# A change to a kernel

A Trainium2 kernel in raw Bass. Each change is traced through the code before it is run; then its result is given, and at the end why.

## The inputs

From the reference program:

~~~python
kernel_name = 'mk_adj_resnorm_d4_adj_r2_1140b7'
~~~

The reference program's inputs, by name, type and shape:

~~~text
x: float32 [64, 128, 128]
adj: float32 [128, 128]
L0_gnn_W: float32 [128, 384]
L1_gnn_W: float32 [3, 128, 128]
L1_gnn_bias: float32 [128]
L2_gnn_W1: float32 [256, 128]
L2_gnn_b1: float32 [256]
L2_gnn_g1: float32 [256]
L2_gnn_be1: float32 [256]
L2_gnn_W2: float32 [128, 256]
L2_gnn_b2: float32 [128]
L2_gnn_g2: float32 [128]
L2_gnn_be2: float32 [128]
L3_gnn_Wg0: float32 [128, 128]
L3_gnn_bg0: float32 [128]
L3_gnn_Wg1: float32 [128, 128]
L3_gnn_bg1: float32 [128]
L3_gnn_Wih: float32 [4, 512, 128]
L3_gnn_Whh: float32 [4, 512, 128]
L3_gnn_bih: float32 [4, 512]
L3_gnn_bhh: float32 [4, 512]
~~~

## The kernel

This version passes the check below. Parts that the changes do not touch are left out, as marked.

~~~python
from contextlib import ExitStack
import concourse.bass as bass
from concourse import mybir
F32 = mybir.dt.float32
F32R = mybir.dt.float32r
ALU = mybir.AluOpType
ACT = mybir.ActivationFunctionType
AX_X = mybir.AxisListType.X
B, N, D = 64, 128, 128
HEADS = 4
HD = D // HEADS
VW = HD + 2
GB = 4
G = B // GB
T = GB * N
TOKENS = B * N
HID = 2
STEPS = 4
GATES = 4
# ... lines 20 to 24 left out
def ds(start, size):
    return bass.ds(start, size)
def need(eng, sem, value):
    if isinstance(value, int) and value <= 0:
        return
    eng.wait_ge(sem, value)
class Turn:
    def __init__(self, m, c, peeled):
        self.m, self.c, self.peeled = m, c, peeled
    def group(self, lag):
        return self.m * 2 + (self.c - lag)
    def half(self, lag):
        return self.m + (self.c - lag) // 2
    def par(self, lag):
        return (self.c - lag) % 2
    def has(self, lag, count=G):
        return not self.peeled or 0 <= self.c - lag < count
def turns(eng, body, first, steady, steady_end, last):
    for c in range(first, steady):
        body(Turn(0, c, True))
    with eng.Fori(0, (steady_end - steady) // 2) as m:
        for u in range(2):
            body(Turn(m, steady + u, False))
    for c in range(steady_end, last):
        body(Turn(0, c, True))
def build(nc, io):
    with ExitStack() as ctx:
        def sb(name, shape, dt=F32, side=None, scope=ctx):
            return scope.enter_context(nc.sbuf_tensor(name, shape, dt, side=side))
        def sem(name):
            return ctx.enter_context(nc.semaphore(name))
        bank = [ctx.enter_context(nc.psum_tensor(f"bank{i}", [128, 512], F32)) for i in range(8)]
# ... lines 57 to 65 left out
        wg = sb("wg", [D, 2, D])
        adj = sb("adj", [N, N], side="right", scope=early)
        adjt = sb("adjt", [N, N])
# ... lines 69 to 73 left out
        row_bias = sb("row_bias", [128, 3, D])
        ident = sb("ident", [128, 128])
        ones_row = sb("ones_row", [1, 128])
        eps_wide = sb("eps_wide", [128, 2 * GB])
        neg_half_wide = sb("neg_half_wide", [128, 2 * GB])
        eps_tile, neg_half = eps_wide[:, 0:GB], neg_half_wide[:, 0:GB]
        zero_wide = sb("zero_wide", [128, 2 * GB])
        bn_tmp = sb("bn_tmp", [128, HID + 1])
        idle_words = sb("idle_words", [128, 8])
# ... lines 83 to 91 left out
        xres = sb("xres", [N, B, D])
# ... lines 93 to 114 left out
        with nc.Block() as block:
            @block.sync
            def _(sp):
                sp.dma_start(adj[:], io["adj"]).then_inc(adj_loaded, 16)
                sp.dma_start(adjt[:], io["adjt"]).then_inc(adj_loaded, 16)
                for tile, name in ((wqkv, "wqkv"), (w_l1, "w_l1"), (rows, "rows"), (w1t, "w1t"), (w2t, "w2t"),
                                   (wg, "wg"), (stage, "lstm_w"), (bn1p, "bn1p"), (bn2p, "bn2p"),
                                   (lstm_b, "lstm_b")):
                    sp.dma_start(tile[:], io[name]).then_inc(weights_loaded, 16)
            @block.gpsimd
            def _(pool):
                pool.memset(ident[:], 0.0).then_inc(pool_setup, 1)
                pool.memset(ones_row[:], 1.0).then_inc(pool_setup, 1)
                pool.memset(neg_half_wide[:], -0.5).then_inc(pool_setup, 1)
                pool.memset(eps_wide[:], EPS).then_inc(pool_setup, 1)
                pool.memset(zero_wide[:], 0.0).then_inc(pool_setup, 1)
                pool.wait_ge(pool_setup, 5)
                pool.affine_select(out=ident[:], in_=ident[:], compare_op=ALU.not_equal, fill=1.0, base=0,
                                   pattern=[[-1, N]], channel_multiplier=1).then_inc(pool_setup, 1)
                pool.wait_ge(adj_loaded, 32)
                pool.affine_select(out=adj_split_t[:, 0, :], in_=adjt[:], compare_op=ALU.is_equal, fill=0.0,
                                   base=0, pattern=[[-1, N]], channel_multiplier=1).then_inc(pool_setup, 1)
                pool.affine_select(out=adj_split_t[:, 1, :], in_=adjt[:], compare_op=ALU.is_gt, fill=0.0,
                                   base=0, pattern=[[-1, N]], channel_multiplier=1).then_inc(pool_setup, 1)
                pool.affine_select(out=adj_split_t[:, 2, :], in_=adjt[:], compare_op=ALU.is_gt, fill=0.0,
                                   base=0, pattern=[[1, N]], channel_multiplier=-1).then_inc(pool_setup, 1)
                pool.wait_ge(dve_setup, 8)
                pool.tensor_tensor(degs[:, 5:6], degs[:, 4:5], neg_half[:, 0:1], ALU.pow).then_inc(pool_setup, 1)
            @block.vector
            def _(dve):
# ... lines 145 to 168 left out
            def _(pe):
                pe.wait_ge(dve_setup, 9)
                pe.wait_ge(pool_setup, 6)
                pe.transpose(bank[0][:, 0:N], anorm[:], ident[:]).then_inc(pe_setup, 1)
                pe.wait_ge(weights_loaded, 16 * WEIGHT_LOADS)
                pe.matmul(bank[1][:, 0:3 * D], ones_row[:], rows[:].rearrange("p a d -> p (a d)"),
                          start=True, stop=True).then_inc(pe_setup, 1)
        P, A, L, Y, H = -1, 0, 1, 2, 3
# ... lines 177 to 198 left out
        xt_ld = [sem(f"xt_ld{i}") for i in range(2)]
        xg_ld = [sem(f"xg_ld{i}") for i in range(2)]
        qh_ld = [sem(f"qh_ld{i}") for i in range(2)]
        bufs_set = sem("bufs_set")
        q_mm, k_mm, v_mm = sem("q_mm"), sem("k_mm"), sem("v_mm")
        q_out, k_out, v_out = sem("q_out"), sem("k_out"), sem("v_out")
        score_mm, score_max, exp_done = sem("score_mm"), sem("score_max"), sem("exp_done")
        pt_mm, pt_out = sem("pt_mm"), sem("pt_out")
        av_mm, av_recip, av_out = sem("av_mm"), sem("av_recip"), sem("av_out")
        s0_done, st0, mv0, ve0, rs0, x1_done, x1b_done = (
            sem("s0_done"), sem("st0"), sem("mv0"), sem("ve0"), sem("rs0"), sem("x1_done"), sem("x1b_done"))
        y_mm, y_out, z_mm = sem("y_mm"), sem("y_out"), sem("z_mm")
        s1_done, st1, mv1, ve1, rs1, x2_done, x2_kept = (
            sem("s1_done"), sem("st1"), sem("mv1"), sem("ve1"), sem("rs1"), sem("x2_done"), sem("x2_kept"))
        g_mm, g_out, h_mm, h_out, h_stat = sem("g_mm"), sem("g_out"), sem("h_mm"), sem("h_out"), sem("h_stat")
        R0, R1, S0, S1, PTB, OB, YB, ZB = bank
        with nc.Block() as block:
            @block.sync
            def _(sp):
                def load_xt(par, group):
                    sp.dma_start(xt_in[:, par, :], io["xt"][:, ds(group * T, T)]).then_inc(xt_ld[par], 16)
                def load_xg(par, group):
                    sp.dma_start(xg[:, par, :], io["x"][:, ds(group * T, T)]).then_inc(xg_ld[par], 16)
                for g in range(2):
                    load_xt(g, g)
                    load_xg(g, g)
                sp.wait_ge(bufs_set, 2)
                def turn(t):
                    if t.has(P):
                        sp.wait_ge(bufs_set, 2)
                        need(sp, q_out, t.group(P) + 1)
                        need(sp, score_mm, (t.group(P) - 1) * GB)
                        for h in range(HEADS):
                            sp.dma_start(q_head[HD * h:HD * (h + 1), t.par(P), h, :],
                                         q_all[HD * h:HD * (h + 1), :]).then_inc(qh_ld[t.par(P)], 16)
                        if not t.peeled or t.c - P + 2 < G:
                            need(sp, v_mm, t.group(P) + 1)
                            load_xt(t.par(P), t.group(P) + 2)
                    if t.has(L) and (not t.peeled or t.c - L + 2 < G):
                        need(sp, s0_done, t.group(L) + 1)
                        load_xg(t.par(L), t.group(L) + 2)
                turns(sp, turn, -1, 3, G - 3, G + 1)
            @block.tensor
            def _(pe):
                pe.wait_ge(weights_loaded, 16 * WEIGHT_LOADS)
                def turn(t):
                    for j in range(GB):
                        s = t.group(A) * GB + j
                        if t.has(A):
# ... lines 248 to 252 left out
                            for h in range(HEADS):
                                mm = pe.matmul(out[:, h * N:(h + 1) * N], q_head[:, t.par(A), h, j * N:(j + 1) * N],
                                               k_t[:, t.par(A), j * N:(j + 1) * N], start=True, stop=True)
                            mm.then_inc(score_mm, 1)
# ... lines 257 to 264 left out
                        if t.has(lag):
                            need(pe, exp_done, s)
                            need(pe, pt_out, s - 1)
                            for h in range(HEADS):
                                mm = pe.transpose(PTB[:, h * N:(h + 1) * N],
                                                  probs[:, (j + 1) % 2, h * N:(h + 1) * N], ident[:])
                            mm.then_inc(pt_mm, 1)
                        if t.has(P):
# ... lines 273 to 284 left out
                            if j == 2:
                                need(pe, q_out, t.group(P) + 1)
                                for b in range(GB):
                                    mm = pe.matmul(R0[:, b * D:(b + 1) * D], xt_in[:, par, b * N:(b + 1) * N],
                                                   wqkv[:, 2 * D:3 * D], start=True, stop=True)
                                mm.then_inc(v_mm, 1)
                        lag = A if j >= 2 else L
                        if t.has(lag):
# ... lines 293 to 296 left out
                            for h in range(HEADS):
                                mm = pe.matmul(OB[:, h * VW:(h + 1) * VW], probs_t[:, j % 2, h * N:(h + 1) * N],
                                               v_one[:, t.par(lag), vb, h * VW:(h + 1) * VW], start=True, stop=True)
                            mm.then_inc(av_mm, 1)
                        if t.has(H) and j == 2:
# ... lines 302 to 305 left out
                            for b in range(GB):
                                mm = pe.matmul(R1[:, b * N:(b + 1) * N], x2[:, b * D:(b + 1) * D],
                                               ahat_t[:], start=True, stop=True)
                            mm.then_inc(g_mm, 1)
# ... lines 310 to 317 left out
                        if t.has(Y):
# ... lines 319 to 321 left out
                            for k in range(3):
                                mm = pe.matmul(ZB[:, j * D:(j + 1) * D], agg3[:, j % 2, k * N:(k + 1) * N],
                                               w_l1[:, k, :], start=(k == 0), stop=(k == 2))
                            mm.then_inc(z_mm, 1)
                turns(pe, turn, -1, 4, G - 2, G + 3)
            @block.scalar
            def _(act):
                def turn(t):
                    for j in range(GB):
# ... lines 331 to 340 left out
                        if t.has(A):
                            need(act, score_max, s + 1)
                            need(act, pt_mm, s - 1)
                            for h in range(HEADS):
                                e = act.activation(probs[:, j % 2, h * N:(h + 1) * N],
                                                   scores[:, j % 2, h * N:(h + 1) * N], ACT.Exp,
                                                   bias=neg_max[:, j % 2, h:h + 1], scale=-1.0)
# ... lines 348 to 352 left out
                        if t.has(H) and j == 3:
                            for k, src in enumerate((R0, R1)):
                                need(act, h_mm, t.group(H) * HID + k + 1)
                                act.activation(wide[k][:, ds(t.group(H) * T, T)], src[:], ACT.Identity,
                                               bias=bn1p[:, 0, k:k + 1]).then_inc(h_out, 1)
                turns(act, turn, -1, 4, G - 2, G + 3)
            @block.vector
            def _(dve):
# ... lines 361 to 365 left out
                def ln_stats(i, src, stat_sem, mv_sem, group):
                    for b in range(GB):
                        dve.bn_stats(ln_st[:, i, b, :], src[:, b * D:(b + 1) * D]).then_inc(stat_sem, 1)
                    need(dve, stat_sem, (group + 1) * GB)
                    carry_waits(GB + i)
                    for b in range(GB):
                        dve.bn_aggr(ln_mv[:, i, b, :], ln_st[:, i, b, :]).then_inc(mv_sem, 1)
                def ln_apply(i, src, dst, done):
# ... lines 374 to 376 left out
                    op.then_inc(done, 1)
                def turn(t):
                    for j in range(GB):
                        s = t.group(A) * GB + j
                        if t.has(A):
# ... lines 382 to 384 left out
                            for h in range(HEADS):
                                cols = slice(h * N, (h + 1) * N)
# ... lines 387 to 405 left out
                        if t.has(lag):
# ... lines 407 to 413 left out
                            dve.tensor_tensor(
                                attn[:, t.par(lag), b * D:(b + 1) * D].rearrange("p (h v) -> p h v", v=HD),
                                o[:, :, 0:HD], recip.unsqueeze(2).broadcast_to([N, HEADS, HD]),
                                ALU.mult).then_inc(av_out, 1)
                        if t.has(H) and j == 0:
                            need(dve, z_mm, (t.group(H) + 1) * GB)
                            need(dve, x1b_done, t.group(H) + 1)
                            dve.tensor_tensor(s1, ZB[:], x1b[:, t.par(H), :], ALU.add).then_inc(s1_done, 1)
# ... lines 422 to 437 left out
                        if t.has(H) and j == 3:
                            for k in range(HID):
                                need(dve, h_out, t.group(H) * HID + k + 1)
                                dve.bn_stats(bn_stats1[:, k, ds(t.group(H), 1), :].rearrange("p a s -> p (a s)"),
                                             wide[k][:, ds(t.group(H) * T, T)]).then_inc(h_stat, 1)
                turns(dve, turn, -1, 4, G - 2, G + 3)
            @block.gpsimd
            def _(pool):
                def rstd(i, mv_sem, eps_sem, done, group):
                    need(pool, mv_sem, (group + 1) * GB)
                    pool.tensor_tensor(ln_rs[:, i, :], ln_mv[:, i, :, 1], eps_tile, ALU.add).then_inc(eps_sem, 1)
                    need(pool, eps_sem, group + 1)
                    pool.tensor_tensor(ln_rs[:, i, :], ln_rs[:, i, :], neg_half, ALU.pow).then_inc(done, 1)
                def turn(t):
# ... lines 452 to 454 left out
                    if t.has(L):
                        need(pool, av_out, (t.group(L) + 1) * GB)
                        need(pool, xg_ld[t.par(L)], (t.half(L) + 1) * 16)
                        need(pool, x1_done, t.group(L))
                        pool.tensor_tensor(s0, attn[:, t.par(L), :], xg[:, t.par(L), :], ALU.add).then_inc(s0_done, 1)
                    if t.has(H):
                        need(pool, x2_done, t.group(H) + 1)
                        pool.tensor_copy(xres[:, ds(t.group(H) * GB, GB), :].rearrange("p b d -> p (b d)"),
                                         x2).then_inc(x2_kept, 1)
                    if t.has(L):
                        rstd(0, mv0, ve0, rs0, t.group(L))
                        need(pool, x1_done, t.group(L) + 1)
                        need(pool, s1_done, t.group(L) - 1)
                        pool.tensor_tensor(x1b[:, t.par(L), :].rearrange("p (b d) -> p b d", d=D),
                                           x1[:, t.par(L), :].rearrange("p (b d) -> p b d", d=D),
                                           row_bias[:, 0:1, :].broadcast_to([N, GB, D]),
                                           ALU.add).then_inc(x1b_done, 1)
                turns(pool, turn, 0, 4, G, G + 3)
        work_a.close()
        wih_hi, wih_lo, whh_hi, whh_lo = (
            sb(n, [D, STEPS, GATES * D], F32R) for n in ("wih_hi", "wih_lo", "whh_hi", "whh_lo"))
        work_b = ctx.enter_context(ExitStack())
        work = sb("work_b", [128, WORK_B], side="right", scope=work_b)
        spot[0] = 0
        hid = carve(2, HID, T)
        bn_pool, bn_dve, w_split = sem("bn_pool"), sem("bn_dve"), sem("w_split")
        relu_done, mlp_mm, y2_out, y2_stat = sem("relu_done"), sem("mlp_mm"), sem("y2_out"), sem("y2_stat")
        def bn_finish_dve(dve, slot, stats, gain, offset, dve_at, pool_at):
            f = bn_fin[:, slot, :]
            dve.bn_aggr(f[:, 0:2], stats).then_inc(bn_dve, 1)
            dve.wait_ge(bn_pool, pool_at + 2)
            dve.tensor_tensor(f[:, 4:5], f[:, 3:4], gain, ALU.mult).then_inc(bn_dve, 1)
            dve.wait_ge(bn_dve, dve_at + 2)
            dve.scalar_tensor_tensor(bn_tmp[:, slot:slot + 1], f[:, 0:1], -1.0, f[:, 4:5],
                                     ALU.mult, ALU.mult).then_inc(bn_dve, 1)
            dve.wait_ge(bn_dve, dve_at + 3)
            dve.tensor_tensor(f[:, 5:6], bn_tmp[:, slot:slot + 1], offset, ALU.add).then_inc(bn_dve, 1)
        def bn_finish_pool(pool, slot, dve_at, pool_at):
            f = bn_fin[:, slot, :]
            pool.wait_ge(bn_dve, dve_at + 1)
            pool.tensor_tensor(f[:, 2:3], f[:, 1:2], eps_tile[:, 0:1], ALU.add).then_inc(bn_pool, 1)
            pool.wait_ge(bn_pool, pool_at + 1)
            pool.tensor_tensor(f[:, 3:4], f[:, 2:3], neg_half[:, 0:1], ALU.pow).then_inc(bn_pool, 1)
        with nc.Block() as block:
            @block.vector
            def _(dve):
                for k in range(HID):
                    bn_finish_dve(dve, k, bn_stats1[:, k, :, :].rearrange("p g s -> p (g s)"),
                                  bn1p[:, 1, k:k + 1], bn1p[:, 2, k:k + 1], 4 * k, 2 * k)
                def turn(t):
                    g = t.group(0)
                    cols = ds(g * T, T)
                    need(dve, mlp_mm, g + 1)
                    dve.tensor_scalar(wide0[:, cols], bank[t.par(0)][:], bn2p[:, 0:1], None, ALU.add) \
                       .then_inc(y2_out, 1)
                    need(dve, y2_out, g + 1)
                    dve.bn_stats(bn_stats2[:, ds(g, 1), :].rearrange("p a s -> p (a s)"), wide0[:, cols]) \
                       .then_inc(y2_stat, 1)
                turns(dve, turn, 0, 2, G, G)
            @block.gpsimd
            def _(pool):
                for k in range(HID):
                    bn_finish_pool(pool, k, 4 * k, 2 * k)
                for n, (hi, lo) in enumerate(((wih_hi, wih_lo), (whh_hi, whh_lo))):
                    raw = stage[:, n * STEPS * GATES * D:(n + 1) * STEPS * GATES * D]
                    pool.tensor_copy(hi[:].rearrange("k s g -> k (s g)"), raw).then_inc(w_split, 1)
                    pool.wait_ge(w_split, 2 * n + 1)
                    pool.tensor_tensor(lo[:].rearrange("k s g -> k (s g)"), raw,
                                       hi[:].rearrange("k s g -> k (s g)").bitcast(F32),
                                       ALU.subtract).then_inc(w_split, 1)
            @block.scalar
            def _(act):
                act.wait_ge(bn_dve, 4 * HID)
                def turn(t):
                    g = t.group(0)
                    need(act, mlp_mm, g - 1)
                    for k in range(HID):
                        act.activation(hid[:, t.par(0), k, :], wide[k][:, ds(g * T, T)], ACT.Relu,
                                       bias=bn_fin[:, k, 5:6], scale=bn_fin[:, k, 4:5]).then_inc(relu_done, 1)
                turns(act, turn, 0, 2, G, G)
            @block.tensor
            def _(pe):
                def turn(t):
                    g = t.group(0)
                    need(pe, y2_out, g - 1)
                    for k in range(HID):
                        need(pe, relu_done, g * HID + k + 1)
                        mm = pe.matmul(bank[t.par(0)][:], w2t[:, k, :], hid[:, t.par(0), k, :],
                                       start=(k == 0), stop=(k == HID - 1))
                    mm.then_inc(mlp_mm, 1)
                turns(pe, turn, 0, 2, G, G)
        work_b.close()
        early.close()
        st_hi, st_lo = sb("st_hi", [D, TOKENS], F32R), sb("st_lo", [D, TOKENS], F32R)
        work_c = ctx.enter_context(ExitStack())
        work = sb("work_c", [128, WORK_C], side="right", scope=work_c)
        spot[0] = 0
        y_bn = carve(2, T)
        s2 = carve(2, T)
        x3 = carve(2, T)
        x3_t = carve(T)
        u0 = carve(T)
        v0 = carve(T)
        u1 = carve(T)
        v1 = carve(T)
        ln2_st = carve(2, GB, 6)
        ln2_mv = carve(2, GB, 2)
# ... lines 562 to 568 stand in the diff
        x3_kept = [sem(f"x3_kept{i}") for i in range(2)]
        xt_mm, xt_out = sem("xt_mm"), sem("xt_out")
# ... lines 571 to 583 stand in the diff
                        else:
                            mm = pe.matmul(out[:, cols], lhs[:, cols], rhs, start=True, stop=True)
                    mm.then_inc(done, 1)
                def turn(t):
# ... lines 588 to 615 stand in the diff
                if not t.peeled or t.c - 1 >= 2:
                    need(eng, x3_kept[t.par(1)], t.half(1) * 16)
            ON_ACT = 2
            @block.scalar
            def _(act):
                act.wait_ge(bn_dve, 4 * (HID + 1))
# ... lines 622 to 633 stand in the diff
                                       bias=bn_fin[:, HID, 5:6], scale=bn_fin[:, HID, 4:5]).then_inc(ybn_done, 1)
                    if t.has(1):
                        need(act, sh2, t.group(1) + 1)
                        x3_free(act, t)
                        p = t.par(1)
                        for b in range(GB - ON_ACT, GB):
                            op = act.activation(x3[:, p, b * D:(b + 1) * D], s2[:, p, b * D:(b + 1) * D],
# ... lines 641 to 651 stand in the diff
                              4 * HID, 2 * HID)
                def turn(t):
                    p = t.par(0)
                    if t.has(0):
                        g = t.group(0)
                        need(dve, bt_mm, g + 1)
                        need(dve, x3_act, g - 1)
# ... lines 659 to 668 stand in the diff
                        dve.tensor_tensor(by_batch(u0), by_batch(U0[:]), row_bias[:, 1:2, :].broadcast_to([N, GB, D]),
                                          ALU.add).then_inc(u0_out, 1)
                    if t.has(1):
                        q = t.par(1)
                        need(dve, rs2, t.group(1) + 1)
                        x3_free(dve, t)
                        for b in range(GB - ON_ACT):
                            op = dve.tensor_scalar(x3[:, q, b * D:(b + 1) * D], s2[:, q, b * D:(b + 1) * D],
                                                   ln2_mv[:, q, b, 0:1], ln2_rs[:, q, b:b + 1], ALU.subtract, ALU.mult)
                        op.then_inc(x3_dve, 1)
                    if t.has(0):
                        need(dve, s2_done, t.group(0) + 1)
                        for b in range(GB):
                            dve.bn_stats(ln2_st[:, p, b, :], s2[:, p, b * D:(b + 1) * D]).then_inc(st2, 1)
                        need(dve, st2, (t.group(0) + 1) * GB)
                        need(dve, sh2, t.group(0) - 1)
                        dve.memset(idle_words[:, p:p + 1], 0.0)
                        for b in range(GB):
                            dve.bn_aggr(ln2_mv[:, p, b, :], ln2_st[:, p, b, :]).then_inc(mv2, 1)
                turns(dve, turn, 0, 4, G, G + 3)
            @block.gpsimd
            def _(pool):
                bn_finish_pool(pool, HID, 4 * HID, 2 * HID)
                def turn(t):
                    if t.has(0):
                        g, p = t.group(0), t.par(0)
                        need(pool, mv2, (g + 1) * GB)
                        pool.tensor_tensor(ln2_ve[:, p, :], ln2_mv[:, p, :, 1], eps_tile, ALU.add).then_inc(ve2, 1)
                        need(pool, ve2, g + 1)
                        need(pool, x3_dve, g - 1)
                        need(pool, x3_act, g - 1)
                        pool.tensor_tensor(ln2_rs[:, p, :], ln2_ve[:, p, :], neg_half, ALU.pow).then_inc(rs2, 1)
                        need(pool, rs2, g + 1)
                        pool.tensor_tensor(ln2_sh[:, p, :], ln2_mv[:, p, :, 0], ln2_rs[:, p, :], ALU.mult) \
                            .then_inc(rm2, 1)
# ... lines 704 to 715 stand in the diff
                    g = t.group(0)
                    need(sp, x3_dve, g + 1)
                    need(sp, x3_act, g + 1)
                    sp.dma_start(xres[:, ds(g * GB, GB), :], by_batch(x3[:, t.par(0), :])) \
                        .then_inc(x3_kept[t.par(0)], 16)
                turns(sp, turn, 0, 2, G, G)
                for par in range(2):
                    sp.wait_ge(x3_kept[par], 16 * (G // 2))
        work_c.close()
        hidden.close()
        tiles_d = ctx.enter_context(ExitStack())
        C = 512
        I_, F_, G_, O_ = range(GATES)
        def tiles(name, shape, dt=F32, scope=tiles_d):
            return [sb(f"{name}{a}", shape, dt, side="right", scope=scope) for a in range(2)]
        mid_hi, mid_lo = tiles("mid_hi", [D, C], F32R), tiles("mid_lo", [D, C], F32R)
        act_i, act_f, act_g, act_o, cell, fc, h_new = (
            tiles(n, [D, C]) for n in ("act_i", "act_f", "act_g", "act_o", "cell", "fc", "h_new"))
        def pair(name):
            return [sem(f"{name}{a}") for a in range(2)]
        gate_mm, gate_out, cell_ops, cell_done, tanh_done, h_full, h_hi, h_lo = map(pair, (
# ... lines 737 to 774 left out
        def nodes_of(states, ps, i, a, t):
            if ps.across == 1:
                batches = states[:, ds((i * 2 + a) * (ps.nb * N), ps.nb * N)]
                return batches.rearrange("p (b n) -> p b n", n=N)[:, :, t:t + (ps.nw - 1) * ps.p + 1:ps.p]
            half, part = divmod(i * 2 + a, ps.across)
            first = part * ps.nw * ps.p + t
# ... lines 781 to 791 left out
        with nc.Block() as block:
            @block.tensor
            def _(pe):
                for ps in passes:
# ... lines 796 to 798 left out
                    def body(i):
                        if ps.p > 1:
                            prev = passes[ps.p - 2]
                            done = prev_steps(prev, ps, i)
                            for a in range(2):
                                need(pe, h_lo[a], done)
                        for t in range(ps.p):
                            for a in range(2):
# ... lines 807 to 812 left out
                                for gate in st.gates:
                                    mm = pe.matmul(out[a][gate], w[0][gate], lo, start=False, stop=st.first)
                                    if st.first:
                                        mm.then_inc(gate_mm[a], 1)
# ... lines 817 to 831 left out
            def _(act):
                tile_of = {I_: act_i, F_: act_f, G_: act_g, O_: act_o}
                def gates_of(ps, st, a):
                    for k, gate in enumerate(st.gates):
# ... lines 836 to 838 left out
                        at = (ps.p - 1) * GATES + gate
                        act.activation(tile_of[gate][a][:, 0:ps.cols], bank[4 * a + gate][:, 0:ps.cols],
                                       ACT.Tanh if gate == G_ else ACT.Sigmoid,
                                       bias=gate_bias[:, at:at + 1]).then_inc(gate_out[a], 1)
# ... lines 843 to 862 left out
            def _(dve):
# ... lines 864 to 879 left out
                def state_of(ps, st, a, i):
                    c = slice(0, ps.cols)
                    need(dve, tanh_done[a], st.n + 1)
                    dve.tensor_tensor(nodes_of(st_hi, ps, i, a, st.t) if st.last else flat(mid_hi[a], ps),
                                      flat(act_o[a], ps), flat(h_new[a], ps), ALU.mult).then_inc(h_hi[a], 1)
                    dve.tensor_tensor(h_new[a][:, c], act_o[a][:, c], h_new[a][:, c], ALU.mult) \
                       .then_inc(h_full[a], 1)
                for ps in passes:
                    def body(i):
                        for t in range(ps.p):
                            st = Step(ps, i, t)
                            if st.first:
# ... lines 892 to 900 left out
            @block.gpsimd
            def _(pool):
                for ps in passes:
                    def body(i):
                        for t in range(ps.p):
                            for a in range(2):
                                st = Step(ps, i, t)
                                hi, lo = ((nodes_of(s, ps, i, a, t) for s in (st_hi, st_lo)) if st.last else
                                          (flat(mid_hi[a], ps), flat(mid_lo[a], ps)))
                                need(pool, h_full[a], st.n + 1)
                                pool.tensor_tensor(lo, flat(h_new[a], ps), hi.bitcast(F32), ALU.subtract) \
                                    .then_inc(h_lo[a], 1)
                    rounds_of(pool, ps, body)
        tiles_d.close()
# ... lines 915 to 1006 stand in the diff
         ("bn1p", (128, 3, HID)), ("bn2p", (128, 3)), ("lstm_b", (D, 2, STEPS * GATES)))
def kernel(**inputs):
    import numpy as np
    import concourse.bacc as bacc
    from concourse.bass_utils import run_bass_kernel_spmd
    a = {k: np.asarray(v) for k, v in inputs.items()}
    cols = lambda v: v.reshape(-1, 128).T
    gates_t = lambda w: w.transpose(2, 0, 1).reshape(D, -1)
    laid = {
        "x": a["x"].transpose(1, 0, 2).reshape(N, B * D),
        "xt": a["x"].transpose(2, 0, 1).reshape(D, TOKENS),
        "adj": a["adj"], "adjt": a["adj"].T, "wqkv": a["L0_gnn_W"],
        "w_l1": a["L1_gnn_W"].transpose(1, 0, 2),
        "rows": np.stack([a["L1_gnn_bias"], a["L3_gnn_bg0"], a["L3_gnn_bg1"]])[None],
        "w1t": a["L2_gnn_W1"].T,
        "w2t": a["L2_gnn_W2"].T.reshape(HID, 128, D).transpose(1, 0, 2),
        "wg": np.stack([a["L3_gnn_Wg0"], a["L3_gnn_Wg1"]], axis=1),
        "lstm_w": np.concatenate([gates_t(a["L3_gnn_Wih"]), gates_t(a["L3_gnn_Whh"])], axis=1),
        "bn1p": np.stack([cols(a[f"L2_gnn_{n}"]) for n in ("b1", "g1", "be1")], axis=1),
        "bn2p": np.concatenate([cols(a[f"L2_gnn_{n}"]) for n in ("b2", "g2", "be2")], axis=1),
        "lstm_b": np.stack([cols(a["L3_gnn_bih"].reshape(-1)), cols(a["L3_gnn_bhh"].reshape(-1))], axis=1),
# ... lines 1028 to 1030 left out
    io = {n: nc.dram_tensor(f"in_{n}", s, F32, kind="ExternalInput").ap() for n, s in _DRAM}
    io["out"] = nc.dram_tensor("out", (N, B * D), F32, kind="ExternalOutput").ap()
# ... lines 1033 to 1035 left out
~~~

## The check

Each version is built for the chip and then run in the instruction-level simulator with its race detector on. The run must end, and the outputs must be finite and agree with the reference within bounds. A version can fail by a data race, a semaphore race, a deadlock, NaN or inf, wrong values, a read of memory that it has not written, or a refusal by the build. The simulator fills memory that was never written with NaN and refuses most reads of bytes that still belong to an earlier tile. The race detector takes semaphore waits and drains, with what follows from them, as order. Queue order serves between TensorE's matmuls and transposes, except in the row-tile case below; on another engine it does not order a compute instruction's write after an earlier compute instruction's read, whatever the distance. It also counts as data races, when nothing orders them, two engines on one PSUM bank and 32-partition quadrant, reads included; two matmuls from different row tiles of one tiling mode into one bank and quadrant; and two Pool instructions in which different Q7 cores both read or both write the same 16 partitions, the cores being counted from each operand's start partition. A wait on an engine's compute instruction covers its earlier compute instructions. Most reads of SBUF or PSUM bytes last written under another tensor's name are refused, padding included.

## Change 1, to the kernel above

~~~diff
--- before.py
+++ after.py
@@ -562,7 +562,8 @@
         ln2_ve = carve(2, GB)
         ln2_rs = carve(2, GB)
         ln2_sh = carve(2, GB)
-        BT, XT, U0, V0, U1, V1 = bank[0:6]
+        BT, XT, U0, V0, V1 = bank[0:5]
+        U1 = bank[5:7]
         ybn_done, bt_mm, s2_done, st2, mv2, ve2, rs2 = (
             sem("ybn_done"), sem("bt_mm"), sem("s2_done"), sem("st2"), sem("mv2"), sem("ve2"), sem("rs2"))
         rm2, sh2, x3_dve, x3_act = sem("rm2"), sem("sh2"), sem("x3_dve"), sem("x3_act")
@@ -571,13 +572,14 @@
         u0_mm, u0_out, v0_mm, v0_out = sem("u0_mm"), sem("u0_out"), sem("v0_mm"), sem("v0_out")
         u1_mm, u1_out, v1_mm, v1_out = sem("u1_mm"), sem("u1_out"), sem("v1_mm"), sem("v1_out")
         v1_hi, v1_lo = sem("v1_hi"), sem("v1_lo")
+        HALVES = (range(0, GB // 2), range(GB // 2, GB))
         def by_batch(a):
             return a.rearrange("p (b d) -> p b d", d=D)
         with nc.Block() as block:
             @block.tensor
             def _(pe):
-                def four(out, lhs, rhs, done):
-                    for b in range(GB):
+                def some(batches, out, lhs, rhs, done):
+                    for b in batches:
                         cols = slice(b * 128, (b + 1) * 128)
                         if rhs is None:
                             mm = pe.transpose(out[:, cols], lhs[:, cols], ident[:])
@@ -588,28 +590,30 @@
                     if t.has(3):
                         need(pe, u0_out, t.group(3) + 1)
                         need(pe, v0_out, t.group(3))
-                        four(V0, u0, adjt[:], v0_mm)
+                        some(range(GB), V0, u0, adjt[:], v0_mm)
                     if t.has(2):
                         need(pe, x3_dve, t.group(2) + 1)
                         need(pe, x3_act, t.group(2) + 1)
                         need(pe, xt_out, t.group(2))
-                        four(XT, x3[:, t.par(2), :], None, xt_mm)
+                        some(range(GB), XT, x3[:, t.par(2), :], None, xt_mm)
                     if t.has(0):
                         need(pe, ybn_done, t.group(0) + 1)
                         need(pe, s2_done, t.group(0))
-                        four(BT, y_bn[:, t.par(0), :], None, bt_mm)
+                        some(range(GB), BT, y_bn[:, t.par(0), :], None, bt_mm)
                     if t.has(3):
                         need(pe, v0_out, t.group(3) + 1)
-                        need(pe, u1_out, t.group(3))
-                        four(U1, v0, wg[:, 1, :], u1_mm)
+                        for half in range(2):
+                            need(pe, u1_out, (t.group(3) - 1) * 2 + half + 1)
+                            some(HALVES[half], U1[half], v0, wg[:, 1, :], u1_mm)
                     if t.has(2):
                         need(pe, xt_out, t.group(2) + 1)
                         need(pe, u0_out, t.group(2))
-                        four(U0, x3_t, wg[:, 0, :], u0_mm)
+                        some(range(GB), U0, x3_t, wg[:, 0, :], u0_mm)
                     if t.has(3):
-                        need(pe, u1_out, t.group(3) + 1)
                         need(pe, v1_out, t.group(3))
-                        four(V1, u1, adjt[:], v1_mm)
+                        for half in range(2):
+                            need(pe, u1_out, t.group(3) * 2 + half + 1)
+                            some(HALVES[half], V1, u1, adjt[:], v1_mm)
                 turns(pe, turn, 0, 4, G, G + 3)
             def x3_free(eng, t):
                 need(eng, xt_mm, t.group(1) - 1)
@@ -622,12 +626,15 @@
                 def turn(t):
                     if t.has(3):
                         need(act, v0_mm, t.group(3) + 1)
-                        need(act, u1_mm, t.group(3))
+                        need(act, u1_mm, t.group(3) * 2)
                         act.activation(v0, V0[:], ACT.Relu).then_inc(v0_out, 1)
                     if t.has(2):
                         need(act, xt_mm, t.group(2) + 1)
                         need(act, u0_mm, t.group(2))
                         act.copy(x3_t, XT[:]).then_inc(xt_out, 1)
+                    if t.has(4):
+                        need(act, v1_lo, t.group(4))
+                        act.activation(v1, V1[:], ACT.Relu).then_inc(v1_out, 1)
                     if t.has(-1):
                         need(act, bt_mm, t.group(-1) - 1)
                         act.activation(y_bn[:, t.par(-1), :], wide0[:, ds(t.group(-1) * T, T)], ACT.Identity,
@@ -641,11 +648,9 @@
                                                 ACT.Identity, bias=ln2_sh[:, p, b:b + 1], scale=ln2_rs[:, p, b:b + 1])
                         op.then_inc(x3_act, 1)
                     if t.has(3):
-                        need(act, v1_mm, t.group(3) + 1)
+                        need(act, v1_mm, t.group(3) * 2 + 2)
                         act.activation(st_hi[:, ds(t.group(3) * T, T)], V1[:], ACT.Relu).then_inc(v1_hi, 1)
-                        need(act, v1_lo, t.group(3))
-                        act.activation(v1, V1[:], ACT.Relu).then_inc(v1_out, 1)
-                turns(act, turn, -1, 5, G - 1, G + 3)
+                turns(act, turn, -1, 5, G - 1, G + 4)
             @block.vector
             def _(dve):
                 bn_finish_dve(dve, HID, bn_stats2[:].rearrange("p g s -> p (g s)"), bn2p[:, 1:2], bn2p[:, 2:3],
@@ -659,10 +664,13 @@
                         dve.tensor_tensor(by_batch(s2[:, p, :]), by_batch(BT[:]), xres[:, ds(g * GB, GB), :],
                                           ALU.add).then_inc(s2_done, 1)
                     if t.has(3):
-                        need(dve, u1_mm, t.group(3) + 1)
-                        need(dve, v1_mm, t.group(3))
-                        dve.tensor_tensor(by_batch(u1), by_batch(U1[:]), row_bias[:, 2:3, :].broadcast_to([N, GB, D]),
-                                          ALU.add).then_inc(u1_out, 1)
+                        for half in range(2):
+                            need(dve, u1_mm, t.group(3) * 2 + half + 1)
+                            need(dve, v1_mm, (t.group(3) - 1) * 2 + half + 1)
+                            cols = slice(half * (T // 2), (half + 1) * (T // 2))
+                            dve.tensor_tensor(by_batch(u1[:, cols]), by_batch(U1[half][:, cols]),
+                                              row_bias[:, 2:3, :].broadcast_to([N, GB // 2, D]),
+                                              ALU.add).then_inc(u1_out, 1)
                     if t.has(2):
                         need(dve, u0_mm, t.group(2) + 1)
                         need(dve, v0_mm, t.group(2))
@@ -704,12 +712,12 @@
                         need(pool, rm2, g + 1)
                         pool.tensor_tensor(ln2_sh[:, p, :], zero_wide[:, 0:GB], ln2_sh[:, p, :], ALU.subtract) \
                             .then_inc(sh2, 1)
-                    if t.has(3):
-                        cols = ds(t.group(3) * T, T)
-                        need(pool, v1_out, t.group(3) + 1)
+                    if t.has(4):
+                        cols = ds(t.group(4) * T, T)
+                        need(pool, v1_out, t.group(4) + 1)
                         pool.tensor_tensor(st_lo[:, cols], v1, st_hi[:, cols].bitcast(F32), ALU.subtract) \
                             .then_inc(v1_lo, 1)
-                turns(pool, turn, 0, 4, G, G + 3)
+                turns(pool, turn, 0, 4, G, G + 4)
             @block.sync
             def _(sp):
                 def turn(t):
@@ -915,92 +923,84 @@
         EB = 2 * GB
         ET = EB * N
         ETURNS = B // EB
-        h_sum = tiles("h_sum", [D, ET], scope=ctx)
-        s3 = tiles("s3", [N, ET], scope=ctx)
-        fin = tiles("fin", [N, ET], scope=ctx)
-        ln3_st = tiles("ln3_st", [N, EB, 6], scope=ctx)
-        ln3_mv = tiles("ln3_mv", [N, EB, 2], scope=ctx)
-        ln3_ve = tiles("ln3_ve", [N, EB], scope=ctx)
-        ln3_rs = tiles("ln3_rs", [N, EB], scope=ctx)
-        ln3_sh = tiles("ln3_sh", [N, EB], scope=ctx)
-        h_sum_done, back_mm, s3_done, st3, mv3, ve3, rs3, rm3, sh3, fin_done = map(sem, (
-            "h_sum_done", "back_mm", "s3_done", "st3", "mv3", "ve3", "rs3", "rm3", "sh3", "fin_done"))
-        fin_st = pair("fin_st")
+        SLOTS = 4
+        def slots(name, shape):
+            return [sb(f"{name}{i}", shape, side="right", scope=ctx) for i in range(SLOTS)]
+        ident_r = sb("ident_r", [128, 128], F32R, side="right", scope=ctx)
+        fin, ln3_st, ln3_mv, ln3_ve, ln3_rs, ln3_sh = (slots(n, s) for n, s in (
+            ("fin", [N, ET]), ("ln3_st", [N, EB, 6]), ("ln3_mv", [N, EB, 2]), ("ln3_ve", [N, EB]),
+            ("ln3_rs", [N, EB]), ("ln3_sh", [N, EB])))
+        ident_r_set, sum_mm, st3, mv3, ve3, rs3, rm3, sh3, fin_done = map(sem, (
+            "ident_r_set", "sum_mm", "st3", "mv3", "ve3", "rs3", "rm3", "sh3", "fin_done"))
+        fin_free = [sem(f"fin_free{i}") for i in range(SLOTS)]
         with nc.Block() as block:
+            @block.tensor
+            def _(pe):
+                for g in range(ETURNS):
+                    need(pe, fin_done, g - SLOTS + 1)
+                    for half in range(2):
+                        out = bank[2 * (g % SLOTS) + half]
+                        first = g * EB + half * GB
+                        pe.matmul(out[:], ident[:], xres[:, first:first + GB, :].rearrange("p b d -> p (b d)"),
+                                  start=True, stop=False)
+                        if g == 0 and half == 0:
+                            pe.wait_ge(ident_r_set, 1)
+                        for b in range(GB):
+                            at = slice((first + b) * N, (first + b + 1) * N)
+                            for part in (st_hi, st_lo):
+                                mm = pe.matmul(out[:, b * D:(b + 1) * D], part[:, at], ident_r[:],
+                                               start=False, stop=part is st_lo and b == GB - 1)
+                        mm.then_inc(sum_mm, 1)
+            @block.vector
+            def _(dve):
+                dve.tensor_copy(ident_r[:], ident[:]).then_inc(ident_r_set, 1)
+                with dve.Fori(0, ETURNS // SLOTS) as m:
+                    for u in range(SLOTS):
+                        g = m * SLOTS + u
+                        for b in range(EB):
+                            if b % GB == 0:
+                                dve.wait_ge(sum_mm, g * 2 + (b // GB + 1))
+                            at = slice(b % GB * D, (b % GB + 1) * D)
+                            dve.bn_stats(ln3_st[u][:, b, :], bank[2 * u + b // GB][:, at]).then_inc(st3, 1)
+                        dve.wait_ge(st3, (g + 1) * EB)
+                        dve.memset(idle_words[:, u:u + 1], 0.0)
+                        for b in range(EB):
+                            dve.bn_aggr(ln3_mv[u][:, b, :], ln3_st[u][:, b, :]).then_inc(mv3, 1)
             @block.gpsimd
             def _(pool):
-                def turn(t):
-                    if t.has(0, ETURNS):
-                        g, par = t.group(0), t.par(0)
-                        need(pool, back_mm, (g - 1) * 2)
-                        pool.tensor_tensor(h_sum[par][:], st_hi[:, ds(g * ET, ET)].bitcast(F32),
-                                           st_lo[:, ds(g * ET, ET)].bitcast(F32), ALU.add).then_inc(h_sum_done, 1)
-                    if t.has(1, ETURNS):
-                        g, par = t.group(1), t.par(1)
-                        mean, var = ln3_mv[par][:, :, 0], ln3_mv[par][:, :, 1]
-                        need(pool, mv3, (g + 1) * EB)
-                        pool.tensor_tensor(ln3_ve[par][:], var, eps_wide[:], ALU.add).then_inc(ve3, 1)
-                        need(pool, ve3, g + 1)
-                        pool.tensor_tensor(ln3_rs[par][:], ln3_ve[par][:], neg_half_wide[:], ALU.pow).then_inc(rs3, 1)
-                        need(pool, rs3, g + 1)
-                        pool.tensor_tensor(ln3_sh[par][:], mean, ln3_rs[par][:], ALU.mult).then_inc(rm3, 1)
-                        need(pool, rm3, g + 1)
-                        pool.tensor_tensor(ln3_sh[par][:], zero_wide[:], ln3_sh[par][:], ALU.subtract) \
-                            .then_inc(sh3, 1)
-                turns(pool, turn, 0, 2, ETURNS, ETURNS + 1)
-            @block.tensor
-            def _(pe):
-                def turn(t):
-                    g, par = t.group(0), t.par(0)
-                    need(pe, h_sum_done, g + 1)
-                    need(pe, s3_done, (g - 1) * 2)
-                    for half in range(2):
-                        for b in range(GB):
-                            at = slice((half * GB + b) * N, (half * GB + b + 1) * N)
-                            mm = pe.transpose(bank[2 * par + half][:, b * D:(b + 1) * D], h_sum[par][:, at], ident[:])
-                        mm.then_inc(back_mm, 1)
-                turns(pe, turn, 0, 2, ETURNS, ETURNS)
-            @block.vector
-            def _(dve):
-                def turn(t):
-                    g, par = t.group(0), t.par(0)
-                    for half in range(2):
-                        need(dve, back_mm, g * 2 + half + 1)
-                        if half == 0:
-                            need(dve, fin_done, g - 1)
-                        dve.tensor_tensor(by_batch(s3[par][:, half * T:(half + 1) * T]),
-                                          by_batch(bank[2 * par + half][:]),
-                                          xres[:, ds(g * EB + half * GB, GB), :], ALU.add).then_inc(s3_done, 1)
-                    need(dve, s3_done, g * 2 + 2)
-                    for b in range(EB):
-                        dve.bn_stats(ln3_st[par][:, b, :], s3[par][:, b * D:(b + 1) * D]).then_inc(st3, 1)
-                    need(dve, st3, (g + 1) * EB)
-                    dve.memset(idle_words[:, par:par + 1], 0.0)
-                    for b in range(EB):
-                        dve.bn_aggr(ln3_mv[par][:, b, :], ln3_st[par][:, b, :]).then_inc(mv3, 1)
-                turns(dve, turn, 0, 2, ETURNS, ETURNS)
+                with pool.Fori(0, ETURNS // SLOTS) as m:
+                    for u in range(SLOTS):
+                        g = m * SLOTS + u
+                        mean, var = ln3_mv[u][:, :, 0], ln3_mv[u][:, :, 1]
+                        pool.wait_ge(mv3, (g + 1) * EB)
+                        pool.tensor_tensor(ln3_ve[u][:], var, eps_wide[:], ALU.add).then_inc(ve3, 1)
+                        pool.wait_ge(ve3, g + 1)
+                        pool.tensor_tensor(ln3_rs[u][:], ln3_ve[u][:], neg_half_wide[:], ALU.pow).then_inc(rs3, 1)
+                        pool.wait_ge(rs3, g + 1)
+                        pool.tensor_tensor(ln3_sh[u][:], mean, ln3_rs[u][:], ALU.mult).then_inc(rm3, 1)
+                        pool.wait_ge(rm3, g + 1)
+                        pool.tensor_tensor(ln3_sh[u][:], zero_wide[:], ln3_sh[u][:], ALU.subtract).then_inc(sh3, 1)
             @block.scalar
             def _(act):
-                def turn(t):
-                    g, par = t.group(0), t.par(0)
-                    need(act, sh3, g + 1)
-                    if not t.peeled or t.c >= 2:
-                        need(act, fin_st[par], t.half(0) * 16)
-                    for b in range(EB):
-                        at = slice(b * D, (b + 1) * D)
-                        op = act.activation(fin[par][:, at], s3[par][:, at], ACT.Identity,
-                                            bias=ln3_sh[par][:, b:b + 1], scale=ln3_rs[par][:, b:b + 1])
-                    op.then_inc(fin_done, 1)
-                turns(act, turn, 0, 2, ETURNS, ETURNS)
+                for u in range(SLOTS):
+                    act.sem_inc(fin_free[u], 16)
+                with act.Fori(0, ETURNS // SLOTS) as m:
+                    for u in range(SLOTS):
+                        act.wait_ge(sh3, m * SLOTS + (u + 1))
+                        act.wait_ge(fin_free[u], m * 16 + 16)
+                        for b in range(EB):
+                            at = slice(b % GB * D, (b % GB + 1) * D)
+                            op = act.activation(fin[u][:, b * D:(b + 1) * D], bank[2 * u + b // GB][:, at],
+                                                ACT.Identity, bias=ln3_sh[u][:, b:b + 1], scale=ln3_rs[u][:, b:b + 1])
+                        op.then_inc(fin_done, 1)
             @block.sync
             def _(sp):
-                def turn(t):
-                    g, par = t.group(0), t.par(0)
-                    need(sp, fin_done, g + 1)
-                    sp.dma_start(io["out"][:, ds(g * ET, ET)], fin[par][:]).then_inc(fin_st[par], 16)
-                turns(sp, turn, 0, 2, ETURNS, ETURNS)
-                for par in range(2):
-                    sp.wait_ge(fin_st[par], 16 * (ETURNS // 2))
+                with sp.Fori(0, ETURNS // SLOTS) as m:
+                    for u in range(SLOTS):
+                        sp.wait_ge(fin_done, m * SLOTS + (u + 1))
+                        sp.dma_start(io["out"][:, ds((m * SLOTS + u) * ET, ET)], fin[u][:]).then_inc(fin_free[u], 16)
+                for u in range(SLOTS):
+                    sp.wait_ge(fin_free[u], 16 * (1 + ETURNS // SLOTS))
 _DRAM = (("x", (N, B * D)), ("xt", (D, TOKENS)), ("adj", (N, N)), ("adjt", (N, N)), ("wqkv", (D, 3 * D)),
          ("w_l1", (D, 3, D)), ("rows", (1, 3, D)), ("w1t", (D, HID * 128)), ("w2t", (128, HID, D)),
          ("wg", (D, 2, D)), ("lstm_w", (D, 2 * STEPS * GATES * D)),
~~~

### Trace

1. Hunks in order.
- Banks: `V1` moves to bank 4; `U1` becomes banks 5 and 6.
- `HALVES`, and `four` becomes `some(batches, ...)`.
- PE turn: the `U1` and `V1` matmuls are split in halves; `u1_mm` and `v1_mm` count 2 per group; waits on `u1_out` are rescaled.
- ACT turn: the `u1_mm` wait is doubled; the write of `v1` from `V1` moves to lag 4; the `v1_mm` wait is doubled; last turn `G + 4`.
- DVE turn: the `u1` add is split in halves; `u1_out` counts 2 per group.
- Pool turn: the `st_lo` subtract moves to lag 4; last turn `G + 4`; `steady` stays 4.
- Last block rewritten: 4 slots, banks 0 to 7, `ident_r` (F32R), `sum_mm`, `fin_free`; `h_sum`, `s3` and their waits are removed.

2. `U1` halves, with g = `t.group(3)`. PE waits `u1_out >= (g-1)*2+half+1`: g=0 gives -1, 0 (skipped); g=1 gives 1, 2; g=15 gives 29, 30. That is the DVE read of the same half in group g-1. Half 0 uses bank 5, columns 0:256; half 1 uses bank 6, columns 256:512. DVE reads the same columns after `u1_mm >= 2g+half+1`. Separate banks, so PE half 1 and DVE half 0 do not collide. Closed.

3. `u1` in SBUF. DVE overwrites half h after `v1_mm >= (g-1)*2+half+1`, the matmuls that read that half for g-1. PE reads it after `u1_out >= 2g+half+1`. ACT overwrites `v0` after `u1_mm >= 2g`, both halves of g-1. The counts agree for g = 0, 7, 15.

4. `V1`, bank 4. PE waits `v1_out >= g` before writing group g. `v1_out` reaches g in ACT turn c = g+3 (group(4) = g-1). The `st_hi` read of group g-1 stands in ACT turn g+2, earlier on ACT, so the wait covers it. Does the moved read of `V1` lack a `v1_mm` wait? ACT passed `need(act, v1_mm, t.group(3) * 2 + 2)` in the previous turn for that same group, and a passed wait orders what follows it on that engine. The last ACT turn c=19 has only lag 4, group 15. Ordered.

5. Cycle in turn c? PE order: V0, XT, BT, U1, U0, V1. ACT order: v0, x3_t copy, v1, y_bn, x3, st_hi. ACT's v1 for group c-4 needs `v1_lo >= c-4`, given by Pool turn c-1, provided the Pool counts are right. PE's V1 needs ACT's v1 of the same turn, which precedes the `v1_mm` wait. No cycle between PE and ACT. The Pool counts are taken next.

6. Pool loop: `turns(pool, turn, 0, 4, G, G + 4)`. Peeled c = 0..3; `Fori(0, (16-4)//2)` gives m = 0..5, with c = 4, 5; tail c = 16..19. In the loop `peeled` is False, so every lag runs. group(4) = 2m + (4-4) or 2m + (5-4): m=0 gives 0, 1; m=5 gives 10, 11. The tail gives 12..15 (c-4 < 16). group(0) runs 4..15 in the loop and is off in the tail. `v1_lo` ends at 16. Is `steady` = 4 too early for lag 4? c-4 = 0 is a valid group, so no.

7. ACT loop: `-1, 5, G-1, G+4`: (15-5)//2 = 5 trips, effective c = 5..14; group(4) 1..10; group(-1) 6..15; peeled c=4 gives group 0; tail c = 15..19 gives groups 11..15. All 16 are covered once.

8. Pool turn c now waits `mv2` for group c, then `v1_out >= c-3` from ACT turn c. ACT turn c reaches v1 after `v0_mm` and `xt_mm` of PE turn c, which need `u0_out`, `x3_dve`, `x3_act` from turn c-1. ACT's `need(act, sh2, group(1)+1)` is Pool turn c-1. Nothing waits forward. Pool reads `st_hi` of group c-4, written by ACT before the `v1_out` increment: covered. ACT rewrites `v1` only after `v1_lo >= group(4)`. Closed.

9. Last block, counts. EB=8, ET=1024, ETURNS=8, SLOTS=4. PE group g uses banks 2(g%4), +1, and waits `fin_done >= g-3`: skipped up to g=3; g=4 needs 1; g=7 needs 4. `fin_done` follows the ACT reads, which follow `sh3`, `mv3`, `st3`, hence the DVE reads of those banks. DVE waits `sum_mm >= 2g+1`, then `2g+2`. ACT and DVE on one bank: ACT reads slot u after `sh3 >= g+1`, when DVE has finished both banks; DVE returns at g+4 only after `sum_mm`, which follows `fin_done >= g+1`. The same chain orders the rewrites of `ln3_st`, `ln3_mv`, `ln3_ve`, `ln3_rs`, `ln3_sh`.

10. Accumulation. The first matmul has `start=True` and writes all 512 columns, 128 partitions: identity times `xres` rows. The Trainium skill, "PSUM — Partial Sum Buffer", states that later matmuls without the first flag add where the bit is set; all bits are set here. `part[:, at]` is [D, N] as stationary, against `ident_r`, giving [N, D]: hi + lo transposed, added to `xres`. This equals the former `s3`. One group per bank.

11. Operands. Both operands of the added matmuls are F32R; `ident_r` is written under its own name by `tensor_copy` from `ident`, a form like the `wih_hi` copy, and PE waits `ident_r_set >= 1` before the first read. Values 0 and 1 are exact. Whether an fp32 matmul and float32r matmuls may share one group, the Trainium skill does not say; this stays open as a build risk. `bn_stats` and the activation each take one PSUM input; bias and scale are SBUF.

12. `fin_free[u]`. ACT adds 16 by `sem_inc`, then at m=0 waits for 16. The DMA that adds the next 16 is issued after `fin_done`, which follows that wait, so only the `sem_inc` can meet it. At m=1 the wait is 32: the first store has landed. The second store follows that wait. SP ends on 16*(1+2) = 48. One DMA in flight per semaphore. The Trainium skill, "DMA: Bandwidth & Descriptors", advises that a DMA semaphore be 0 at first DMA use; here it stands at 16, a deviation, with all waits on multiples of 16. The `sem_inc` carries no data claim at m=0, since `fin` is fresh.

13. `memset(idle_words[:, u:u+1])`: u < 8 columns. The rewrite at m=1 follows `st3` waits on later DVE instructions, which cover it. Space: formerly 6 × 4 KiB large tiles, now 4 × 4 KiB plus 512 bytes: smaller.

14. No certain fault was found. The possible ones, by order of meeting: a build refusal of the mixed-dtype group or of the preset DMA semaphore, then a semaphore complaint on `fin_free`. The riskiest new access is the lag-4 read of `V1`, closed by the earlier `v1_mm` wait and by `need(pe, v1_out, t.group(3))`. The forecast is a pass.

Verdict before the run: it passes the check (chance of passing: 70 in 100).

### Result

The version passed the check.

## Why change 1 passed

A near version failed with a data race:

~~~text
PsumBankConflict: PSUM bank conflict (core 0): DVE READ(bank4) and the earlier PE WRITE(bank4) both use PSUM bank 4, partitions 0-31, and nothing orders them: the earlier instruction is PE instruction #1286 and engine DVE is only synchronized with PE instructions through #1284.
Prior Instruction I-3139 :  PE Matmult out=[dt.float32@bank4_set+384:[[512, 128], [1, 128]]] in=[dt.float32@wg_set+128:[[256, 128], [1, 128]], dt.float32@work_c_set+4480:[[5760, 128], [1, 128]]] start_tensor_calc=True stop_tensor_calc=True tile_size=(128, 128) tile_position=(0, 0)  update:S[u1_mm]++1
[cut]
~~~

From that version to this one (the hunks that bear on the fault; 3 others are left out):

~~~diff
--- before.py
+++ after.py
@@ -563,5 +563,6 @@
         ln2_rs = carve(2, GB)
         ln2_sh = carve(2, GB)
-        BT, XT, U0, V0, U1, V1 = bank[0:6]
+        BT, XT, U0, V0, V1 = bank[0:5]
+        U1 = bank[5:7]
         ybn_done, bt_mm, s2_done, st2, mv2, ve2, rs2 = (
             sem("ybn_done"), sem("bt_mm"), sem("s2_done"), sem("st2"), sem("mv2"), sem("ve2"), sem("rs2"))
@@ -604,5 +605,5 @@
                         for half in range(2):
                             need(pe, u1_out, (t.group(3) - 1) * 2 + half + 1)
-                            some(HALVES[half], U1, v0, wg[:, 1, :], u1_mm)
+                            some(HALVES[half], U1[half], v0, wg[:, 1, :], u1_mm)
                     if t.has(2):
                         need(pe, xt_out, t.group(2) + 1)
@@ -668,5 +669,5 @@
                             need(dve, v1_mm, (t.group(3) - 1) * 2 + half + 1)
                             cols = slice(half * (T // 2), (half + 1) * (T // 2))
-                            dve.tensor_tensor(by_batch(u1[:, cols]), by_batch(U1[:, cols]),
+                            dve.tensor_tensor(by_batch(u1[:, cols]), by_batch(U1[half][:, cols]),
                                               row_bias[:, 2:3, :].broadcast_to([N, GB // 2, D]),
                                               ALU.add).then_inc(u1_out, 1)
~~~

The easiest place to break is the split of the `U1` stage into halves. TensorE issues half 1 right after half 0, held only by `u1_out` of the previous group, while VectorE starts on half 0 at `need(dve, u1_mm, t.group(3) * 2 + half + 1)`, one increment in. The line `U1 = bank[5:7]`, with `U1[half]` on both engines, puts half 0 in bank 5 and half 1 in bank 6, so the two never meet.

In the near version `U1` was bank 4 alone. The message names a write at `bank4_set+384`, columns 384 to 511, that updates `u1_mm`: the last matmul of half 1, #1286. VectorE was synchronized through #1284, likely the last matmul of half 0, and its read is likely columns 0 to 255.

The rule: two engines on one PSUM bank and quadrant need order even on disjoint columns. The message applies it, and the Trainium skill, "PSUM — Partial Sum Buffer", reports a hardware error and wrong data for it on trn2. In the kernel before the change, `u1_mm` rose once per group, after all four matmuls, so VectorE's wait covered every write of the bank.

The trace in hindsight. The forecast was right. Step 2 decided it: "Separate banks, so PE half 1 and DVE half 0 do not collide." Step 14 ranked the lag-4 read of `V1` as the riskiest access; the near version's run points to the `U1` halves. Step 11 rested on a likeness, "a form like the `wih_hi` copy"; step 13 compared only the last block's tiles. The pass settles the open doubts of steps 11 and 12 for the build and the simulator: the mixed fp32 and float32r group and the preset `fin_free` are accepted. On a chip both are not run.

To carry over. When a PSUM stage is split so that a reader starts on one part while TensorE still writes the next, check that the parts lie in different banks or quadrants; disjoint columns of one bank do not separate them.
